# Expert-weight broadcast moved from VectorE shuffles to a DRAM round trip on the SP queue, with the weight and output buffers re-placed

A Trainium2 kernel in raw Bass, reviewed for correctness before it was run.

## The reference

~~~python
import numpy as np
import jax
import jax.numpy as jnp
def _softmax(x, axis=-1):
    return jax.nn.softmax(x, axis=axis)
def _gelu(x):
    return jax.nn.gelu(x, approximate=True)
def _silu(x):
    return jax.nn.silu(x)
def _sigmoid(x):
    return jax.nn.sigmoid(x)
def _layernorm(x, axis=-1, eps=1e-05):
    m = jnp.mean(x, axis=axis, keepdims=True)
    v = jnp.var(x, axis=axis, keepdims=True)
    return (x - m) / jnp.sqrt(v + eps)
def _scatter_add(tgt, idx, src, axis=0):
    return tgt.at[idx].add(src)
def _segment_sum(src, seg, n):
    return jax.ops.segment_sum(src, seg, n)
kernel_name = 'mk_flamingo_gated_d1_seqx_r4_dbfaab'
def setup_inputs(seed: int=0):
    np.random.seed(seed)
    _w = jnp.asarray
    def _rec_inputs():
        import jax
        import jax.numpy as jnp
        _rk = jax.random.key(seed)
        x = -1.394e-06 + 0.9999 * jax.random.normal(jax.random.fold_in(_rk, 1), (16, 256, 256), jnp.float32)
        _lenS = 256 - jax.random.randint(jax.random.fold_in(_rk, 7), (16,), 0, max(1, 256 // 4) + 1, jnp.int32)
        _lenS2 = 120 - jax.random.randint(jax.random.fold_in(_rk, 8), (16,), 0, max(1, 120 // 4) + 1, jnp.int32)
        _ctx_1024P = jax.random.normal(jax.random.fold_in(_rk, 11), (16, 16, 256), jnp.float32)
        _ctx_1024c = jax.random.dirichlet(jax.random.fold_in(_rk, 511), 0.3 * jnp.ones((16,), jnp.float32), (16, 120))
        _ctx_1024t = jnp.einsum('bsk,bkd->bsd', _ctx_1024c, _ctx_1024P)
        _ctx_1024t = _ctx_1024t * jax.lax.rsqrt(jnp.mean(jnp.square(_ctx_1024t)) + 1e-12) * 0.953939
        ctx_1024 = 7.22013e-05 + 1.00017 * (_ctx_1024t + 0.3 * jax.random.normal(jax.random.fold_in(_rk, 611), (16, 120, 256), jnp.float32))
        _g = jax.random.normal(jax.random.fold_in(_rk, 9001), (2, 1), jnp.float32)
        _g = jnp.sign(_g) * jnp.maximum(jnp.abs(_g), 1.0) + (_g == 0) * 1.0
        g_xattn = _g[0]
        g_ffn = _g[1]
        return (x, ctx_1024, g_xattn, g_ffn)
    x, ctx_1024, g_xattn, g_ffn = _rec_inputs()
    def _L0_xattn_setup():
        import jax, jax.numpy as jnp
        import numpy as np
        L_IN, L_OUT = (512, 256)
        D_IN, D_OUT, D_POS = (256, 256, 64)
        B = 4
        EPS = 1e-05
        def _layernorm(x, g, b):
            m = jnp.mean(x, axis=-1, keepdims=True)
            v = jnp.mean(jnp.square(x - m), axis=-1, keepdims=True)
            return (x - m) * jax.lax.rsqrt(v + EPS) * g + b
        def _ffn(x, g, be, W1, b1, W2, b2):
            y = _layernorm(x, g, be)
            y = jax.nn.silu(y @ W1 + b1)
            y = y @ W2 + b2
            return y + x
        key = jax.random.key(seed)
        ks = jax.random.split(key, 24)
        s = lambda k, shp, sc=0.02: jax.random.normal(k, shp, dtype=jnp.float32) * sc
        d = {'z': jax.random.normal(ks[0], (B, L_IN, D_IN), dtype=jnp.float32), 'x': jax.random.normal(ks[1], (B, L_OUT, D_OUT), dtype=jnp.float32), 'pe': jax.random.normal(ks[2], (L_IN, D_POS), dtype=jnp.float32), 'W_in': s(ks[3], (D_IN, D_OUT)), 'b_in': jnp.zeros((D_OUT,), jnp.float32), 'g_ln': jnp.ones((D_OUT,), jnp.float32), 'beta_ln': jnp.zeros((D_OUT,), jnp.float32), 'Wp1': s(ks[4], (D_POS, D_POS + D_OUT)), 'bp1': jnp.zeros((D_POS + D_OUT,), jnp.float32), 'Wp2': s(ks[5], (D_POS + D_OUT, D_OUT)), 'bp2': jnp.zeros((D_OUT,), jnp.float32), 'a': jax.random.normal(ks[6], (1,), dtype=jnp.float32), 'g1': jnp.ones((D_OUT,), jnp.float32), 'be1': jnp.zeros((D_OUT,), jnp.float32), 'W1a': s(ks[7], (D_OUT, 2 * D_OUT)), 'b1a': jnp.zeros((2 * D_OUT,), jnp.float32), 'W1b': s(ks[8], (2 * D_OUT, D_OUT)), 'b1b': jnp.zeros((D_OUT,), jnp.float32), 'g2': jnp.ones((D_OUT,), jnp.float32), 'be2': jnp.zeros((D_OUT,), jnp.float32), 'W2a': s(ks[9], (D_OUT, 2 * D_OUT)), 'b2a': jnp.zeros((2 * D_OUT,), jnp.float32), 'W2b': s(ks[10], (2 * D_OUT, D_OUT)), 'b2b': jnp.zeros((D_OUT,), jnp.float32)}
        return d
    _L0_xattn_all = _L0_xattn_setup()
    _L0_xattn_in = {k: v for k, v in _L0_xattn_all.items() if k in ('pe', 'W_in', 'b_in', 'g_ln', 'beta_ln', 'Wp1', 'bp1', 'Wp2', 'bp2', 'a', 'g1', 'be1', 'W1a', 'b1a', 'W1b', 'b1b', 'g2', 'be2', 'W2a', 'b2a', 'W2b', 'b2b')}
    del _L0_xattn_all
    def _L0_ffn_setup():
        import jax, jax.numpy as jnp
        import numpy as np
        BS, L, D = (4, 512, 256)
        H, E, K = (8, 16, 2)
        HD = D // H
        I = 1024 // H
        key = jax.random.key(seed)
        ks = jax.random.split(key, 10)
        s = lambda k, shp, fan: jax.random.normal(k, shp, jnp.float32) / np.sqrt(fan)
        return {'x': jax.random.normal(ks[0], (BS, L, D), jnp.float32), 'Wm': s(ks[1], (D, D), D), 'bm': jnp.zeros((D,), jnp.float32), 'expert_emb': jax.random.normal(ks[2], (HD, E), jnp.float32), 'W1': s(ks[3], (E, HD, I), HD), 'b1': jnp.zeros((E, I), jnp.float32), 'W2': s(ks[4], (E, I, HD), I), 'b2': jnp.zeros((E, HD), jnp.float32), 'Wo': s(ks[5], (D, D), D), 'bo': jnp.zeros((D,), jnp.float32)}
    _L0_ffn_all = _L0_ffn_setup()
    _L0_ffn_in = {k: v for k, v in _L0_ffn_all.items() if k in ('Wm', 'bm', 'expert_emb', 'W1', 'b1', 'W2', 'b2', 'Wo', 'bo')}
    del _L0_ffn_all
    return {'x': x, 'ctx_1024': ctx_1024, 'g_xattn': g_xattn, 'g_ffn': g_ffn, 'L0_xattn_pe': _L0_xattn_in['pe'], 'L0_xattn_W_in': _L0_xattn_in['W_in'], 'L0_xattn_b_in': _L0_xattn_in['b_in'], 'L0_xattn_g_ln': _L0_xattn_in['g_ln'], 'L0_xattn_beta_ln': _L0_xattn_in['beta_ln'], 'L0_xattn_Wp1': _L0_xattn_in['Wp1'], 'L0_xattn_bp1': _L0_xattn_in['bp1'], 'L0_xattn_Wp2': _L0_xattn_in['Wp2'], 'L0_xattn_bp2': _L0_xattn_in['bp2'], 'L0_xattn_a': _L0_xattn_in['a'], 'L0_xattn_g1': _L0_xattn_in['g1'], 'L0_xattn_be1': _L0_xattn_in['be1'], 'L0_xattn_W1a': _L0_xattn_in['W1a'], 'L0_xattn_b1a': _L0_xattn_in['b1a'], 'L0_xattn_W1b': _L0_xattn_in['W1b'], 'L0_xattn_b1b': _L0_xattn_in['b1b'], 'L0_xattn_g2': _L0_xattn_in['g2'], 'L0_xattn_be2': _L0_xattn_in['be2'], 'L0_xattn_W2a': _L0_xattn_in['W2a'], 'L0_xattn_b2a': _L0_xattn_in['b2a'], 'L0_xattn_W2b': _L0_xattn_in['W2b'], 'L0_xattn_b2b': _L0_xattn_in['b2b'], 'L0_ffn_Wm': _L0_ffn_in['Wm'], 'L0_ffn_bm': _L0_ffn_in['bm'], 'L0_ffn_expert_emb': _L0_ffn_in['expert_emb'], 'L0_ffn_W1': _L0_ffn_in['W1'], 'L0_ffn_b1': _L0_ffn_in['b1'], 'L0_ffn_W2': _L0_ffn_in['W2'], 'L0_ffn_b2': _L0_ffn_in['b2'], 'L0_ffn_Wo': _L0_ffn_in['Wo'], 'L0_ffn_bo': _L0_ffn_in['bo']}
def reference(x, ctx_1024, g_xattn, g_ffn, L0_xattn_pe, L0_xattn_W_in, L0_xattn_b_in, L0_xattn_g_ln, L0_xattn_beta_ln, L0_xattn_Wp1, L0_xattn_bp1, L0_xattn_Wp2, L0_xattn_bp2, L0_xattn_a, L0_xattn_g1, L0_xattn_be1, L0_xattn_W1a, L0_xattn_b1a, L0_xattn_W1b, L0_xattn_b1b, L0_xattn_g2, L0_xattn_be2, L0_xattn_W2a, L0_xattn_b2a, L0_xattn_W2b, L0_xattn_b2b, L0_ffn_Wm, L0_ffn_bm, L0_ffn_expert_emb, L0_ffn_W1, L0_ffn_b1, L0_ffn_W2, L0_ffn_b2, L0_ffn_Wo, L0_ffn_bo):
    import jax
    import jax.numpy as jnp
    def _L0_xattn_ref(z, x, pe, W_in, b_in, g_ln, beta_ln, Wp1, bp1, Wp2, bp2, a, g1, be1, W1a, b1a, W1b, b1b, g2, be2, W2a, b2a, W2b, b2b):
        import jax, jax.numpy as jnp
        import numpy as np
        L_IN, L_OUT = (512, 256)
        D_IN, D_OUT, D_POS = (256, 256, 64)
        B = 4
        EPS = 1e-05
        def _layernorm(x, g, b):
            m = jnp.mean(x, axis=-1, keepdims=True)
            v = jnp.mean(jnp.square(x - m), axis=-1, keepdims=True)
            return (x - m) * jax.lax.rsqrt(v + EPS) * g + b
        def _ffn(x, g, be, W1, b1, W2, b2):
            y = _layernorm(x, g, be)
            y = jax.nn.silu(y @ W1 + b1)
            y = y @ W2 + b2
            return y + x
        L = L_IN
        z = z @ W_in + b_in
        zn = _layernorm(z, g_ln, beta_ln)
        fz = jnp.fft.rfft(zn, n=2 * L, axis=1)
        h = jax.nn.silu(pe @ Wp1 + bp1) @ Wp2 + bp2
        window = jnp.exp(-jnp.arange(L, dtype=jnp.float32) * jnp.exp(a[0]))
        wfh = jnp.fft.rfft(window[:, None] * h, n=2 * L, axis=0)
        cwhz = jnp.fft.irfft(wfh[None] * fz, n=2 * L, axis=1)[:, :L]
        idx = jnp.arange(L_OUT) * L // L_OUT
        dcwhz = cwhz[:, idx]
        xr = _ffn(x, g1, be1, W1a, b1a, W1b, b1b)
        y = xr * dcwhz
        y = _ffn(y, g2, be2, W2a, b2a, W2b, b2b)
        return y
    def _L0_ffn_ref(x, Wm, bm, expert_emb, W1, b1, W2, b2, Wo, bo):
        import jax, jax.numpy as jnp
        import numpy as np
        BS, L, D = (4, 512, 256)
        H, E, K = (8, 16, 2)
        HD = D // H
        I = 1024 // H
        bs, L_, d = x.shape
        h = x @ Wm + bm
        t = h.reshape(bs * L_ * H, HD)
        logits = t @ expert_emb
        w = jax.nn.softmax(logits, axis=-1)
        topw, topi = jax.lax.top_k(w, K)
        hmid = jax.nn.gelu(jnp.einsum('td,edi->tei', t, W1) + b1, approximate=False)
        eo = jnp.einsum('tei,eio->teo', hmid, W2) + b2
        sel = jnp.take_along_axis(eo, topi[:, :, None], axis=1)
        comb = (sel * topw[:, :, None]).sum(axis=1)
        out = comb.reshape(bs, L_, d)
        return out @ Wo + bo
    x = x + jnp.tanh(g_xattn[0]) * _L0_xattn_ref(ctx_1024, _layernorm(x, axis=-1), L0_xattn_pe, L0_xattn_W_in, L0_xattn_b_in, L0_xattn_g_ln, L0_xattn_beta_ln, L0_xattn_Wp1, L0_xattn_bp1, L0_xattn_Wp2, L0_xattn_bp2, L0_xattn_a, L0_xattn_g1, L0_xattn_be1, L0_xattn_W1a, L0_xattn_b1a, L0_xattn_W1b, L0_xattn_b1b, L0_xattn_g2, L0_xattn_be2, L0_xattn_W2a, L0_xattn_b2a, L0_xattn_W2b, L0_xattn_b2b)
    x = x + jnp.tanh(g_ffn[0]) * _L0_ffn_ref(_layernorm(x, axis=-1), L0_ffn_Wm, L0_ffn_bm, L0_ffn_expert_emb, L0_ffn_W1, L0_ffn_b1, L0_ffn_W2, L0_ffn_b2, L0_ffn_Wo, L0_ffn_bo)
    return x
_drawn_inputs = setup_inputs
def setup_inputs(seed=0):
    import zlib
    import numpy as np
    out = dict(_drawn_inputs(seed))
    spreads = {'L0_xattn_b_in': (0.0, 0.337),
     'L0_xattn_g_ln': (1.0, 0.6),
     'L0_xattn_beta_ln': (0.0, 0.8),
     'L0_xattn_bp1': (0.0, 0.552),
     'L0_xattn_bp2': (0.0, 0.1),
     'L0_xattn_g1': (1.0, 0.6),
     'L0_xattn_be1': (0.0, 0.8),
     'L0_xattn_b1a': (0.0, 0.8),
     'L0_xattn_b1b': (0.0, 0.8),
     'L0_xattn_g2': (1.0, 0.6),
     'L0_xattn_be2': (0.0, 1.647),
     'L0_xattn_b2a': (0.0, 0.282),
     'L0_xattn_b2b': (0.0, 0.1),
     'L0_ffn_bm': (0.0, 0.1),
     'L0_ffn_b1': (0.0, 0.298),
     'L0_ffn_b2': (0.0, 0.1),
     'L0_ffn_bo': (0.0, 0.1)}
    factors = {'L0_xattn_pe': 2.863, 'L0_xattn_Wp1': 2.934, 'L0_xattn_W1a': 7.872, 'L0_xattn_W1b': 7.744}
    for name, (base, spread) in spreads.items():
        noise = np.random.default_rng([zlib.crc32(name.encode()), seed]).standard_normal(out[name].shape)
        drawn = base * np.exp(spread * noise) if base else spread * noise
        out[name] = jnp.asarray(drawn.astype(out[name].dtype))
    for name, factor in factors.items():
        out[name] = (out[name] * factor).astype(out[name].dtype)
    return out
~~~

## The kernel before

This version passed the check below.

Parts that the change does not touch are left out, as marked.

~~~python
import itertools
from contextlib import ExitStack
import numpy as np
import concourse.bass as bass
from concourse import mybir
ALU = mybir.AluOpType
ACT = mybir.ActivationFunctionType
AX = mybir.AxisListType
F32 = mybir.dt.float32
F16 = mybir.dt.float16
NB = 8
NC = 32
CH = 8
L = 316
K2 = 60
SL = CH * 256
TR = 5
SC = 64.0
EPS = 1e-5
BIG = -1e30
NH = 3
N = 256
C_G1, C_BE1, C_B1A, C_G2, C_BE2, C_B2A, C_BM = 0, 2, 4, 8, 10, 12, 16
C_BP1, C_BP2, C_A, C_GX, C_GF, C_B2 = 18, 21, 23, 24, 25, 26
C_N = 42
R_BIN, R_GLN, R_BLN, R_B1B, R_B2B, R_BO = range(6)
THREE = ("hh", "hl", "lh")
UPTO = {2: 5, 3: 9, 4: 13, 5: 17, 6: 21, 7: 25, 8: 32}
WT_AT = {10: 5, 25: 6, 41: 7}
LG_AT = 26
def turn2(b):
    return 8 if b == 0 else 7 + 2 * b
def turn3(b):
    return 10 + 2 * b if b < 7 else 23
def chunks(s):
    return range(UPTO.get(s - 1, 0), UPTO.get(s, 0))
# ... lines 37 to 48 left out
def output_uses():
    out = []
    for n in range(N + 1):
# ... lines 52 to 55 left out
        if n >= 1:
            out.append(("down", n - 1))
        if n >= 32 and n % 32 in (4, 7, 10, 13):
            out.append(("fin", 4 * (n // 32 - 1) + (n % 32 - 4) // 3))
    return out + [("fin", 28 + t) for t in range(4)]
def flamingo_kernel(nc, xd, ctxT, peT, wp1, wp2, win, w1a, w1b, w2a, w2b, wm, wo,
                    ew1, ew2, eb, cols, rows, ident, ramp, tvec, ones, out):
    with ExitStack() as ctx:
        def sb(name, cols_, dt=F32):
            return ctx.enter_context(nc.sbuf_tensor(name, [128, cols_], dt))
        def sem(name):
            return ctx.enter_context(nc.semaphore(name))
        XR = sb("XR", 8192)
        DC = sb("DC", 8192)
        RA = sb("RA", 16384)
        WK = sb("WK", 11264)
        W1 = {h: sb("W1" + h, 2048, F16) for h in "hl"}
        W2 = {h: sb("W2" + h, 2048, F16) for h in "hl"}
        WM = {h: sb("WM" + h, 512, F16) for h in "hl"}
        WO = {h: sb("WO" + h, 512, F16) for h in "hl"}
        EB = {h: sb("EB" + h, 64, F16) for h in "hl"}
        EW1 = sb("EW1", 2048, F16)
        EW2 = sb("EW2", 512)
        CV = sb("CV", C_N)
        BR = sb("BR", 512, F16)
        RB = sb("RB", 256)
        ON = sb("ON", 128, F16)
        ID = sb("ID", 128)
        RMP = sb("RMP", 512)
        SM = sb("SM", 512)
        PT = ctx.enter_context(nc.psum_tensor("PT", [128, 1024], F32))
        PA = ctx.enter_context(nc.psum_tensor("PA", [128, 2048], F32))
        PB = ctx.enter_context(nc.psum_tensor("PB", [128, 1024], F32))
        wpd = nc.dram_tensor("wpd", [2, 2, 256 * L], F16, kind="Internal")
        RZ = W2["l"][:, 0:1536].bitcast(F32)
        RVS = WK[0:33, 10240:10752]
        GX, GF, GXS, GFS = SM[:, 2:3], SM[:, 3:4], SM[:, 4:5], SM[:, 5:6]
        XS = [WK[:, 1024 * i:1024 * i + 1024] for i in range(2)]
        hid = RA[:, 2112:3648]
        wnd = RA[:, 3648:4160]
        whf = RA[:, 4160:6688].rearrange("p (k a n) -> p k a n", k=2, a=2)[:, :, :, 0:L]
        whs = {h: RA[:, 6688 + 632 * i:6688 + 632 * (i + 1)].bitcast(F16).rearrange("p (k a n) -> p k a n", k=2, a=2)
               for i, h in enumerate("hl")}
        ZH = RA[:, 10240:12288].bitcast(F16).rearrange("p (b d) -> p b d", b=16)
        ZL = RA[:, 12288:14336].bitcast(F16).rearrange("p (b d) -> p b d", b=16)
        zf = DC[:, 3840:7936]
        zst, zmv = SM[:, 16:112], SM[:, 112:144]
        zr, nm = SM[:, 144:160], SM[:, 304:320]
        zf3 = zf[0:120].rearrange("p (b n) -> p b n", b=16)
        XN0 = [RA[:, 14336:15360], RA[:, 15360:16384], WK[:, 10240:11264]]
        XN = WK[:, 2048:3072]
        XT = [{h: WK[:, 3072 + 1024 * i + 512 * j:3072 + 1024 * i + 512 * j + 512].bitcast(F16)
               for j, h in enumerate("hl")} for i in range(2)]
        XF = [WK[:, 5120 + 512 * k:5632 + 512 * k] for k in range(2)]
        S = {h: WK[:, 6144 + 1024 * j:6144 + 1024 * j + 1024].bitcast(F16) for j, h in enumerate("hl")}
        SF = [WK[:, 8192 + 512 * i:8192 + 512 * i + 512] for i in range(4)]
        SMX = WK[:, 10240:11264]
        CO = [RMP, EW2]
        WSP = DC
        DC4 = DC[:, :].rearrange("p (b h d) -> p h d b", b=16, h=2)
        CS, CF = PT[:, 0:512], PT[:, 512:1024]
        TS = RA[:, :].bitcast(F16).rearrange("p (h n) -> p h n", h=8)
        SXA = W1["h"][:, :].bitcast(F32)
        SXB = W1["l"][:, :].bitcast(F32)
        RX, RQ, RF = SXA[:, 512:1024], SXB[:, 0:512], SXB[:, 512:1024]
        RD, RG, WH = SXA[:, 0:512], SMX[:, 0:512], SMX[:, 512:1024]
        rm, rs_, rm2, rr, rm0 = (SM[:, 320 + 32 * i:352 + 32 * i] for i in range(5))
        HB = [WK[:, 2048 * i:2048 * i + 2048] for i in range(NH)]
        WB = [WK[:, 6144 + 512 * i:6144 + 512 * i + 512] for i in range(2)] + [
            DC[:, 1024 * i + 512:1024 * i + 1024] for i in (2, 3)]
        PR = [WK[:, 7168:7680], WK[:, 7680:8192], DC[:, 4608:5120]]
        AC = [WK[:, 8192 + 512 * i:8192 + 512 * i + 512] for i in range(2)]
        CM = {h: WK[:, 9216 + 512 * j:9216 + 512 * j + 512].bitcast(F16) for j, h in enumerate("hl")}
        OB = [DC[:, 1024 * i + 512:1024 * i + 1024] for i in range(2)]
        PRE = [PA[:, 0:1024], PA[:, 1024:2048], PT[:, :]]
        pt_list = transposer_uses()
        pt_at = {u: i for i, u in enumerate(pt_list)}
        po_list = output_uses()
        po_at = {u: i for i, u in enumerate(po_list)}
        def pt(kind, i, k):
            if kind == "turn" and i < NB:
                return PA[:, 512 * k:512 * k + 512]
            i = pt_at[kind, i, k] % 2
            return PT[:, 512 * i:512 * i + 512]
        def po(*use):
            i = po_at[use] % 2
            return PB[:, 512 * i:512 * i + 512]
        def row(i):
            return RZ[:, 256 * i:256 * i + 256]
        def col(i):
            return CV[:, i:i + 1]
        def slot(c):
            return RA[:, (c % TR) * SL:(c % TR + 1) * SL].bitcast(F16)
        def heads_of(b):
            return {h: WSP[:, 1024 * b + 512 * j:1024 * b + 512 * j + 512].bitcast(F16) for j, h in enumerate("hl")}
        def iteration(n):
            return n // 32, n // 16 % 2, n % 16
        l_x = [[sem(f"l_x{k}{i}") for i in range(2)] for k in range(2)]
        l_h, l_cv, l_w1a, l_h2, l_id, l_z = (sem("l_" + n) for n in ("h", "cv", "w1a", "h2", "id", "z"))
        l_rv, l_w1, l_w2, l_w3, l_one, l_bo = (sem("l_" + n) for n in ("rv", "w1", "w2", "w3", "one", "bo"))
        s_wp = sem("s_wp")
        l_T = [sem(f"l_T{i}") for i in range(TR)]
        s_ts = [sem(f"s_ts{b}") for b in range(NB)]
        s_out = [sem(f"s_out{u}") for u in range(2)]
        p_hid, p_tap, p_ctx, p_turn, p_l1, p_l2 = (sem("p_" + n) for n in ("hid", "tap", "ctx", "turn", "l1", "l2"))
        p_conv, p_flip, p_head, p_lg, p_wt = (sem("p_" + n) for n in ("conv", "flip", "head", "lg", "wt"))
        p_up, p_down, p_fin = (sem("p_" + n) for n in ("up", "down", "fin"))
        a_tanh, a_w1h, a_hid, a_ea, a_wnd, a_br = (sem("a_" + n) for n in ("tanh", "w1h", "hid", "ea", "wnd", "br"))
        a_zn, a_zh, a_w2h, a_wm, a_wo, a_eb, a_ew = (sem("a_" + n) for n in ("zn", "zh", "w2h", "wm", "wo", "eb", "ew"))
        a_hi, a_turn, a_silu, a_co, a_hh, a_head = (sem("a_" + n) for n in ("hi", "turn", "silu", "co", "hh", "head"))
        a_exp, a_wt, a_gelu = (sem("a_" + n) for n in ("exp", "wt", "gelu"))
        v_gs, v_w1l, v_ea, v_tap, v_whs, v_ctx = (sem("v_" + n) for n in ("gs", "w1l", "ea", "tap", "whs", "ctx"))
        v_zst, v_zag, v_zep, v_znm, v_zn, v_zgb = (sem("v_" + n) for n in ("zst", "zag", "zep", "znm", "zn", "zgb"))
        v_zl, v_dc, v_x0, v_cs = (sem("v_" + n) for n in ("zl", "dc", "x0", "cs"))
        v_rv, v_br, v_w2l, v_wm, v_wo, v_eb, v_ew = (sem("v_" + n) for n in ("rv", "br", "w2l", "wm", "wo", "eb", "ew"))
        v_st, v_ag, v_ep, v_nm = (sem("v_" + n) for n in ("st", "ag", "ep", "nm"))
        v_out, v_gate, v_sum, v_max, v_rd, v_rt = (sem("v_" + n) for n in ("out", "gate", "sum", "max", "rd", "rt"))
        v_sh, v_mul, v_cm, v_fin = (sem("v_" + n) for n in ("sh", "mul", "cm", "fin"))
        g_half, g_zero, g_one, g_zpow, g_pow = (sem("g_" + n) for n in ("half", "zero", "one", "zpow", "pow"))
        g_lo, g_slo, g_gate, g_hlo = (sem("g_" + n) for n in ("lo", "slo", "gate", "hlo"))
        g_bo, g_xo, g_ac, g_cm = (sem("g_" + n) for n in ("bo", "xo", "ac", "cm"))
        def pt_freed(kind, i, k):
            return {"turn": (a_turn, 2 * i + k + 1), "conv": (a_co, i + 1), "flip": (v_dc, i + 1),
                    "head": (a_head, 2 * i + k + 1), "wt": (a_wt, i + 1)}[kind]
        def po_freed(kind, i):
            return {"down": (v_mul, i + 1), "fin": (v_fin, i + 1), "wt": (a_wt, i + 1), "lg": (v_rd, i + 1)}[kind]
        def xt_freed(t):
            if t < 8:
                return p_l1, 4 * t + 4
            for b in range(NB):
                if t == turn2(b):
                    return p_l1, 4 * (8 + b) + 4
                if t == turn3(b):
                    return p_head, 2 * b + 2
        def gated(b):
            return (v_gate, b + 1) if b < 2 else (g_gate, b - 1)
        def summed(n):
            b, g, e = iteration(n)
            return (g_ac, 15 * (n // 16) + e) if e else (v_mul, n + 1)
        def ew_mixed():
            return v_ew, 2
        def sync_program(sp):
# ... lines 198 to 200 left out
            def load_T(c):
                if c < TR:
                    sp.wait_ge(s_wp, 64)
                else:
                    sp.wait_ge(p_conv, c - TR + 1)
                for a in range(2):
                    for i in range(2):
                        src = bass.AP(tensor=wpd, offset=(2 * a + i) * 256 * L + c * CH * L, ap=[[1, K2], [L, CH], [1, 256]])
                        sp.dma_start(slot(c)[a * K2:(a + 1) * K2, i * SL:(i + 1) * SL].rearrange("p (d n) -> p d n", n=256),
                                     src).then_inc(l_T[c % TR], 16)
            def by_part(w):
                return w.rearrange("(k p) n -> p k n", p=128)
# ... lines 213 to 218 left out
            sp.dma_start(RA[:, 1600:2112], tvec).then_inc(l_h2, 16)
            sp.dma_start(DC[:, 0:3840], ctxT).then_inc(l_z, 16)
            sp.dma_start(XR[:, 7168:7680], by_part(win)).then_inc(l_z, 16)
            sp.dma_start(RZ[:, :], rows[:, 0:768]).then_inc(l_z, 16)
# ... lines 223 to 227 left out
            for i, h in enumerate("hl"):
                sp.wait_ge(v_whs, i + 1)
                for a in range(2):
                    sp.dma_start(wpd.ap()[a, i, :].rearrange("(k p n) -> p k n", k=2, n=L),
                                 whs[h][:, :, a, :]).then_inc(s_wp, 16)
            sp.wait_ge(v_x0, 1)
# ... lines 234 to 253 left out
                    for b in range(2):
                        sp.wait_ge(v_x0, 7 + b)
                        load_x(1, b)
            sp.wait_ge(p_conv, NC)
            sp.wait_ge(v_out, NB)
            sp.dma_start(TS[96:98, :, :], ones.rearrange("p (h n) -> p h n", h=8)).then_inc(l_one, 16)
            sp.wait_ge(p_flip, NC)
            sp.dma_start(EW2[:, :], ew2).then_inc(l_w3, 16)
            sp.dma_start(RMP[:, :], ramp).then_inc(l_w3, 16)
            def spread_heads(b):
                ht = heads_of(b)
                sp.wait_ge(a_hh, 2 * b + 2)
                sp.wait_ge(g_hlo, 2 * b + 2)
                for q in range(4):
                    for r in range(3):
                        sp.dma_start(TS[32 * r:32 * r + 32, q:8:4, 512 * b:512 * b + 512],
                                     ht["hhl"[r]][32 * q:32 * q + 32, :].rearrange("p (g n) -> p g n", g=2)).then_inc(s_ts[b], 16)
            for s in range(NB):
                if s >= 1 and s + 1 < NB:
                    sp.wait_ge(v_out, 8 + s)
                    load_x(1, s + 1)
                if s >= 2:
                    spread_heads(s - 2)
            spread_heads(6)
            spread_heads(7)
            for b in range(NB):
                for u in range(2):
                    sp.wait_ge(v_fin, 4 * b + 2 * u + 2)
                    r0 = 512 * b + 256 * u
                    sp.dma_start(out[r0:r0 + 256, :].rearrange("(t p) n -> p t n", p=128),
                                 OB[u].rearrange("p (t n) -> p t n", t=2)).then_inc(s_out[u], 16)
            for u in range(2):
                sp.wait_ge(s_out[u], 16 * NB)
        def tensor_program(pe):
            def take_pt(*use):
                i = pt_at[use]
                if i >= 2:
                    pe.wait_ge(*pt_freed(*pt_list[i - 2]))
                return pt(*use)
            def take_po(*use):
                i = po_at[use]
                if i >= 2:
                    pe.wait_ge(*po_freed(*po_list[i - 2]))
                return po(*use)
            def taps_hidden():
                pe.wait_ge(l_h, 32)
                for n in range(3):
                    m = 128 if n < 2 else 64
                    pe.matmul(PA[0:m, 512 * n:512 * n + 512], RA[0:64, 512 + 128 * n:512 + 128 * n + m], RA[0:64, 0:512],
                              start=True, stop=True).then_inc(p_hid, 1)
            def taps(d):
                pe.wait_ge(a_hid, 3)
                pe.wait_ge(l_h2, 48)
                for k in range(3):
                    m = 128 if k < 2 else 64
                    a = pe.matmul(PB[:, 512 * d:512 * d + 512], RA[0:m, 832 + 256 * k + 128 * d:832 + 256 * k + 128 * d + 128],
                                  hid[0:m, 512 * k:512 * k + 512], start=(k == 0), stop=(k == 2))
                a.then_inc(p_tap, 1)
            def context(p):
                q0 = 2 * (p % 2)
                pe.wait_ge(l_z, 48)
                if p < 2:
                    pe.wait_ge(a_hid, 3)
                else:
                    pe.wait_ge(v_ctx, p - 1)
                for b in range(4):
                    bb = 4 * p + b
                    for k in range(2):
                        a = pe.matmul(PA[0:120, 512 * q0 + 256 * b:512 * q0 + 256 * b + 256],
                                      DC[:, 1920 * k + 120 * bb:1920 * k + 120 * bb + 120],
                                      XR[:, 7168 + 256 * k:7168 + 256 * k + 256], start=(k == 0), stop=(k == 1))
                a.then_inc(p_ctx, 1)
            def turn(t, src):
                for k in range(2):
                    if t >= NB:
                        bank = take_pt("turn", t, k)
                    else:
                        bank = pt("turn", t, k)
                        if t:
                            pe.wait_ge(a_silu, 4 * (t - 1) + k + 1)
                    for i in range(4):
                        a = pe.transpose(bank[:, 128 * i:128 * i + 128], src[:, 256 * i + 128 * k:256 * i + 128 * k + 128], ID[:, :])
                    a.then_inc(p_turn, 1)
            def layer1(j, t, w):
                pe.wait_ge(a_hi, 2 * t + 2)
                pe.wait_ge(g_lo, 2 * t + 2)
                xt = XT[t % 2]
                for n in range(4):
                    pa = PA[:, 512 * n:512 * n + 512]
                    if j and (n > 1 or j >= NB):
                        pe.wait_ge(a_silu, 4 * (j - 1) + n + 1)
                    for i, (k, (a, b)) in enumerate((k, ab) for k in range(2) for ab in THREE):
# ... lines 346 to 348 left out
            def layer2(j, w):
                pe.wait_ge(g_slo, 4 * j + 4)
                for t in range(4):
                    o = PB[:, 256 * t:256 * t + 256]
                    pe.matmul(o, ON[0:33, :], BR[0:33, 256 * (j // NB):256 * (j // NB) + 256], start=True, stop=False)
                    for i, (k, (a, b)) in enumerate((k, ab) for k in range(4) for ab in THREE):
                        m = pe.matmul(o, S[b][:, 512 * k + 128 * t:512 * k + 128 * t + 128],
                                      w[a][:, 1024 + 256 * k:1024 + 256 * k + 256],
                                      start=False, stop=(i == 11))
                m.then_inc(p_l2, 1)
            def conv(c):
                s = slot(c)
# ... lines 361 to 386 left out
            def heads(b):
                t = turn3(b)
                xt = XT[t % 2]
                pe.wait_ge(a_hi, 2 * t + 2)
                pe.wait_ge(g_lo, 2 * t + 2)
                for g in range(2):
                    bank = take_pt("head", b, g)
# ... lines 394 to 397 left out
            def logits(b, p):
                ht = heads_of(b)
                pe.wait_ge(a_hh, 2 * b + 2)
                pe.wait_ge(g_hlo, 2 * b + 2)
                for t in range(4):
                    for g in range(2):
                        for j, (a, bb) in enumerate(THREE):
                            m = pe.matmul(p[:, 128 * t:128 * t + 128].rearrange("p (q g e) -> p q g e", q=4, g=2)[:, :, g, :],
                                          ht[bb][:, 512 * g + 128 * t:512 * g + 128 * t + 128], EB[a][:, :],
                                          start=(j == 0), stop=(j == 2))
                m.then_inc(p_lg, 1)
            def weights_turned(b, bank):
                pe.wait_ge(v_rt, 14 * b + 14)
# ... lines 411 to 424 left out
            for s in range(1, NB + 1):
# ... lines 426 to 428 left out
                if s == 1:
# ... lines 430 to 432 left out
                    pe.wait_ge(g_one, 1)
                else:
                    pe.wait_ge(v_out, s - 1)
                layer2(s - 1, W1)
# ... lines 437 to 440 left out
            for s in range(NB):
# ... lines 442 to 462 left out
                if s >= 1:
                    pe.wait_ge(v_nm, turn3(s - 1) + 1)
                    turn(turn3(s - 1), WSP[:, 1024 * (s - 1):1024 * s])
            def up(k):
                n, p = divmod(k, 2)
                b, g, e = iteration(n)
                if k >= 3:
                    pe.wait_ge(a_gelu, k - 2)
                elif k == 2:
                    pe.wait_ge(a_head, 16)
                if p == 0 and g == 0 and e == 0:
                    pe.wait_ge(s_ts[b], 192)
                if k == 0:
# ... lines 476 to 485 left out
                m.then_inc(p_up, 1)
            def down(n):
                b, g, e = iteration(n)
                hb = HB[n % NH]
                o = take_po("down", n)
                if n >= N - 2:
                    pe.wait_ge(a_gelu, 2 * n + 2)
# ... lines 493 to 496 left out
            def finish(b, t):
                pf = take_po("fin", 4 * b + t)[:, 0:256]
                pe.wait_ge(g_cm, 2 * b + 2)
                for i, (g, (a, bb)) in enumerate((g, ab) for g in range(2) for ab in THREE):
# ... lines 501 to 532 left out
        def vector_program(ve):
            def split_lo(w, hi, lo, done):
                ve.scalar_tensor_tensor(out=lo, in0=w, scalar=SC, in1=hi, op0=ALU.mult, op1=ALU.subtract).then_inc(done, 1)
            def place(i):
                o = 160 + 48 * (i % 3)
                return SM[:, o:o + 24], SM[:, o + 24:o + 32], SM[:, o + 32:o + 36]
            def norm_stats(i, src):
                sm, mv, rs = place(i)
                for t in range(4):
# ... lines 542 to 549 left out
            def norm_eps(i):
                sm, mv, rs = place(i)
                ve.wait_ge(v_ag, i + 1)
                ve.tensor_scalar(rs, mv[:, 1:8:2], EPS, None, ALU.add).then_inc(v_ep, 1)
            def apply(src, dst, mv, rs, done):
                for t in range(4):
                    a = ve.tensor_scalar(dst[:, 256 * t:256 * t + 256], src[:, 256 * t:256 * t + 256],
                                         mv[:, 2 * t:2 * t + 1], rs[:, t:t + 1], ALU.subtract, ALU.mult)
                a.then_inc(done, 1)
            def norm_apply(i, src, dst):
                sm, mv, rs = place(i)
                ve.wait_ge(g_pow, i + 1)
# ... lines 562 to 582 left out
            def gated_norm(b, step):
# ... lines 584 to 591 left out
                else:
                    ve.wait_ge(p_turn, 2 * turn2(b - 1) + 2 if b else 16)
                    norm_apply(i, src, XN)
            def third_norm(b, step):
# ... lines 596 to 649 left out
            def first_out(b):
                ve.wait_ge(p_l2, b + 1)
                if b == 0:
                    ve.wait_ge(v_x0, b + 1)
# ... lines 654 to 665 left out
            def gate(b):
                xr = XR[:, 1024 * b:1024 * b + 1024]
                ve.wait_ge(v_out, b + 1)
                ve.wait_ge(v_dc, NC)
                ve.tensor_tensor(xr, xr, DC[:, 1024 * b:1024 * b + 1024], ALU.mult).then_inc(v_gate, 1)
            def second_sum(b):
                xs = XS[b % 2]
# ... lines 673 to 675 left out
            def second_out(b):
                ve.wait_ge(p_l2, 9 + b)
                ve.wait_ge(v_sum, b + 1)
                ve.scalar_tensor_tensor(out=XR[:, 1024 * b:1024 * b + 1024], in0=PB[:, :], scalar=GXS, in1=XS[b % 2],
                                        op0=ALU.mult, op1=ALU.add).then_inc(v_out, 1)
            def g16(ap):
                return ap.rearrange("p (a e) -> p a e", e=16)
            def b16(ap):
                return ap.unsqueeze(2).broadcast_to([128, 32, 16])
            def less_max(b, p):
                ve.wait_ge(p_lg, b + 1)
                ve.tensor_reduce(rm0, g16(p), AX.X, ALU.max).then_inc(v_max, 1)
                ve.wait_ge(v_max, b + 1)
# ... lines 689 to 692 left out
            def route(b, i):
                v = 14 * b
                if i == 0:
                    ve.wait_ge(v_rd, b + 1)
                    if b:
                        ve.wait_ge(v_rt, v)
                    else:
                        ve.wait_ge(l_w3, 32)
                    m = ve.scalar_tensor_tensor(out=RQ, in0=RD, scalar=0.0, in1=RMP[:, :], op0=ALU.is_equal, op1=ALU.mult)
# ... lines 702 to 734 left out
                elif i == 12:
                    ve.wait_ge(v_rt, v + 12)
                    m = ve.tensor_tensor(RF, RF, RG, ALU.add)
                else:
                    ve.wait_ge(v_rt, v + 13)
                    if b:
# ... lines 741 to 829 left out
            for s in range(NB):
# ... lines 831 to 833 left out
                if s >= 1:
                    second_out(s - 1)
                r = iter(range(4, 14) if s >= 3 else ())
                third = iter(range(4) if s else ())
                gn = iter(range(4) if s + 1 < NB else ())
                for ch in "rlrlnlrnrnlrn" + "e" + "r" * 10:
                    if ch == "r":
                        for i in itertools.islice(r, 1):
                            route(s - 3, i)
                    elif ch == "l":
                        for i in itertools.islice(third, 1):
                            third_norm(s - 1, i)
                    elif ch == "n":
                        for i in itertools.islice(gn, 1):
                            gated_norm(s + 1, i)
                    elif s >= 2:
                        less_max(s - 2, PB[:, 0:512])
                second_sum(s)
            second_out(7)
            for i in range(3):
                third_norm(7, i)
            route(5, 0)
            route(5, 1)
            third_norm(7, 3)
            route(5, 2)
            route(5, 3)
            less_max(6, PB[:, 0:512])
            def spread(n):
                b, g, e = iteration(n)
                if n % 32 == 0:
                    ve.wait_ge(a_wt, b + 1)
                if n == 0:
                    ve.wait_ge(g_hlo, 16)
                    ve.wait_ge(g_lo, 48)
                    ve.wait_ge(p_l2, 16)
                    ve.wait_ge(p_lg, 7)
                ve.stream_shuffle(WB[n % 4], WSP[:, 1024 * b:1024 * b + 512], [16 * g + e] * 32).then_inc(v_sh, 1)
            def down(n):
                b, g, e = iteration(n)
                dst = PR[n % 3] if e else AC[g]
                ve.wait_ge(p_down, n + 1)
                ve.wait_ge(v_sh, n + 1)
                if e == 0 and b:
                    ve.wait_ge(g_cm, 2 * (b - 1) + g + 1)
                elif e and n > 3:
                    m = n - 3 if (n - 3) % 16 else n - 4
                    ve.wait_ge(*summed(m))
                ve.scalar_tensor_tensor(out=dst, in0=po("down", n), scalar=col(C_B2 + e), in1=WB[n % 4],
                                        op0=ALU.add, op1=ALU.mult).then_inc(v_mul, 1)
                if e == 15:
                    ve.wait_ge(*summed(n))
                    if g == 0 and b:
                        ve.wait_ge(p_fin, 4 * b)
                    ve.tensor_copy(CM["h"][:, 512 * g:512 * g + 512], AC[g]).then_inc(v_cm, 1)
            def finish(b, t):
                u = t // 2
                ve.wait_ge(p_fin, 4 * b + t + 1)
                ve.wait_ge(g_xo, 4 * b + t + 1)
                if t % 2 == 0 and b:
                    ve.wait_ge(s_out[u], 16 * b)
                ve.scalar_tensor_tensor(
                    out=OB[u][:, 256 * (t % 2):256 * (t % 2) + 256], in0=po("fin", 4 * b + t)[:, 0:256], scalar=GFS,
                    in1=XR[:, 1024 * b + 256 * t:1024 * b + 256 * t + 256], op0=ALU.mult, op1=ALU.add).then_inc(v_fin, 1)
            spread(0)
            for n in range(N + 1):
                if n < 10:
                    route(5, n + 4)
                elif 11 <= n < 25:
                    route(6, n - 11)
                elif n == LG_AT:
                    less_max(7, po("lg", 7))
                elif 27 <= n < 41:
                    route(7, n - 27)
                if n >= 1:
                    down(n - 1)
                if n + 1 < N:
                    spread(n + 1)
                if n >= 32 and n % 32 in (4, 7, 10, 13):
                    finish(n // 32 - 1, (n % 32 - 4) // 3)
            for t in range(4):
                finish(NB - 1, t)
        def scalar_program(ac):
            def split_hi(w, hi, done):
                ac.activation(hi, w, ACT.Copy, scale=SC).then_inc(done, 1)
            def turn(t, gcol, bcol):
                for k in range(2):
                    bank = pt("turn", t, k)
                    aff = dict(func=ACT.Copy) if gcol is None else dict(func=ACT.Identity, scale=col(gcol + k), bias=col(bcol + k))
                    ac.wait_ge(p_turn, 2 * t + k + 1)
                    if k == 0 and t >= 2:
                        ac.wait_ge(*xt_freed(t - 2))
                    ac.activation(XT[t % 2]["h"][:, 512 * k:512 * k + 512], bank, **aff).then_inc(a_hi, 1)
                    if t:
                        ac.wait_ge(g_lo, 2 * t + k - 1)
                    ac.activation(XF[k], bank, **aff).then_inc(a_turn, 1)
            def layer1(j, bcol):
                for n in range(4):
                    pa = PA[:, 512 * n:512 * n + 512]
                    ac.wait_ge(p_l1, 4 * j + n + 1)
                    if j and n == 0:
                        ac.wait_ge(p_l2, j)
                    ac.activation(S["h"][:, 512 * n:512 * n + 512], pa, ACT.Silu, scale=1.0 / SC, bias=col(bcol + n))
                    if j:
                        ac.wait_ge(g_slo, 4 * j + n - 3)
                    if j >= 10 and n >= 2:
                        ac.wait_ge(g_hlo, 2 * (j - 10) + n - 1)
                    ac.activation(SF[n], pa, ACT.Silu, scale=1.0 / SC, bias=col(bcol + n)).then_inc(a_silu, 1)
            def conv_sums(c):
                ac.wait_ge(p_conv, c + 1)
# ... lines 943 to 945 left out
            def heads(b):
                ht = heads_of(b)
                for g in range(2):
                    bank = pt("head", b, g)
                    ac.wait_ge(p_head, 2 * b + g + 1)
                    ac.activation(ht["h"][:, 512 * g:512 * g + 512], bank, ACT.Identity, scale=1.0 / SC,
                                  bias=col(C_BM + g)).then_inc(a_hh, 1)
                    if b < 7:
                        ac.wait_ge(g_slo, 4 * min(9 + b, 15) + 3 + g)
                    else:
                        ac.wait_ge(g_hlo, 13 + g)
                    ac.activation(SF[2 + g], bank, ACT.Identity, scale=1.0 / SC, bias=col(C_BM + g)).then_inc(a_head, 1)
            def exp(b):
                ac.wait_ge(v_rd, b + 1)
# ... lines 960 to 962 left out
            def weights(b, bank):
                ac.wait_ge(p_wt, b + 1)
                ac.wait_ge(s_ts[b], 192)
                ac.activation(WSP[:, 1024 * b:1024 * b + 512], bank, ACT.Copy).then_inc(a_wt, 1)
            ac.wait_ge(l_cv, 16)
            ac.activation(SM[:, 2:4], CV[:, C_GX:C_GX + 2], ACT.Tanh).then_inc(a_tanh, 1)
            for n in range(3):
                m = 128 if n < 2 else 64
                ac.wait_ge(p_hid, n + 1)
                ac.activation(hid[0:m, 512 * n:512 * n + 512], PA[0:m, 512 * n:512 * n + 512], ACT.Silu,
                              bias=CV[0:m, C_BP1 + n:C_BP1 + n + 1]).then_inc(a_hid, 1)
            ac.activation(SM[:, 0:1], col(C_A), ACT.Exp).then_inc(a_ea, 1)
            ac.wait_ge(v_ea, 1)
            ac.wait_ge(l_h2, 48)
# ... lines 977 to 1033 left out
            def gelu(k):
# ... lines 1035 to 1038 left out
                elif k == 2:
                    ac.wait_ge(g_lo, 48)
                    ac.wait_ge(p_head, 16)
                ac.activation(HB[n % NH][:, 1024 * p:1024 * p + 1024], PRE[k % 3], ACT.Gelu, scale=1.0 / SC).then_inc(a_gelu, 1)
# ... lines 1043 to 1049 left out
            for n in range(N + 1):
                if n in WT_AT:
                    weights(WT_AT[n], po("wt", WT_AT[n]))
                if n == 11:
                    exp(6)
# ... lines 1055 to 1059 left out
        def pool_program(po_):
            def power(i):
                o, n = 160 + 48 * (i % 3) + 32, 8 if i < NB else 4
                po_.wait_ge(v_ep, i + 1)
                po_.tensor_tensor(SM[:, o:o + n], SM[:, o:o + n], SM[:, 6:7].broadcast_to([128, n]), ALU.pow).then_inc(g_pow, 1)
            def turn_lo(t):
                for k in range(2):
                    hi, lo = (XT[t % 2][h][:, 512 * k:512 * k + 512] for h in "hl")
                    po_.wait_ge(a_turn, 2 * t + k + 1)
                    po_.tensor_tensor(lo, XF[k], hi, ALU.subtract).then_inc(g_lo, 1)
            def layer1_lo(j):
                for n in range(4):
                    sh, sl = (S[h][:, 512 * n:512 * n + 512] for h in "hl")
                    po_.wait_ge(a_silu, 4 * j + n + 1)
                    po_.tensor_tensor(sl, SF[n], sh, ALU.subtract).then_inc(g_slo, 1)
            def add_row(x):
                x = x.rearrange("p (t n) -> p t n", n=256)
                return po_.tensor_tensor(x, x, RB[:, :].unsqueeze(1).broadcast_to(list(x.shape)), ALU.add)
            def heads_lo(b):
                ht = heads_of(b)
                for g in range(2):
                    po_.wait_ge(a_head, 2 * b + g + 1)
                    po_.tensor_tensor(ht["l"][:, 512 * g:512 * g + 512], SF[2 + g], ht["h"][:, 512 * g:512 * g + 512],
                                      ALU.subtract).then_inc(g_hlo, 1)
            def gate(b):
                xr = XR[:, 1024 * b:1024 * b + 1024]
                po_.wait_ge(v_out, b + 1)
                po_.wait_ge(v_dc, NC)
                po_.tensor_tensor(xr, xr, DC[:, 1024 * b:1024 * b + 1024], ALU.mult).then_inc(g_gate, 1)
            po_.memset(SM[:, 6:7], -0.5).then_inc(g_half, 1)
            po_.memset(whf, 0.0).then_inc(g_zero, 1)
# ... lines 1091 to 1125 left out
            for n in range(N + 1):
                if n == 2:
                    po_.wait_ge(l_bo, 16)
                    po_.wait_ge(a_tanh, 1)
                    po_.tensor_scalar(RB[:, :], RB[:, :], GF, None, ALU.mult).then_inc(g_bo, 1)
                if n < N and n % 32 in (14, 18, 22, 26):
                    b, t = n // 32, (n % 32 - 14) // 4
                    if n == 14:
# ... lines 1134 to 1136 left out
                if n >= 1:
                    m = n - 1
                    b, g, e = iteration(m)
                    if e:
                        po_.wait_ge(v_mul, m + 1)
                        if e > 1:
                            po_.wait_ge(*summed(m - 1))
                        po_.tensor_tensor(AC[g], AC[g], PR[m % 3], ALU.add).then_inc(g_ac, 1)
                    if e == 15:
                        hi, lo = (CM[h][:, 512 * g:512 * g + 512] for h in "hl")
                        po_.wait_ge(v_cm, 2 * b + g + 1)
                        po_.tensor_tensor(lo, AC[g], hi, ALU.subtract).then_inc(g_cm, 1)
        block = ctx.enter_context(nc.Block())
# ... lines 1150 to 1164 left out
def kernel(**inputs):
# ... lines 1166 to 1169 left out
    X, F = "L0_xattn_", "L0_ffn_"
# ... lines 1171 to 1178 left out
    cols = np.concatenate([
        byp(a[X + "g1"]), byp(a[X + "be1"]), byp(a[X + "b1a"]), byp(a[X + "g2"]), byp(a[X + "be2"]),
        byp(a[X + "b2a"]), byp(a[F + "bm"]), byp(bp1), byp(a[X + "bp2"]), one(a[X + "a"]),
        one(a["g_xattn"]), one(a["g_ffn"]), np.tile(a[F + "b2"].T, (4, 1))], axis=1)
# ... lines 1183 to 1188 left out
    ew1 = np.concatenate([np.tile(a[F + "W1"].transpose(1, 0, 2).reshape(32, 2048), (3, 1)),
                          np.tile(a[F + "b1"].reshape(1, 2048), (2, 1))])
    ew2 = a[F + "W2"].transpose(1, 0, 2).reshape(128, 512)
    ramp = np.broadcast_to(np.tile(np.arange(16, 0, -1, dtype=f32), 32)[None, :], (128, 512))
# ... lines 1193 to 1202 left out
    for name, v in ins:
        v = np.ascontiguousarray(v)
        arrays[f"in_{name}"] = v
        args.append(nc.dram_tensor(f"in_{name}", v.shape, _mybir.dt.from_np(v.dtype), kind="ExternalInput").ap())
    args.append(nc.dram_tensor("out_0", (4096, 256), _mybir.dt.float32, kind="ExternalOutput").ap())
# ... lines 1208 to 1211 left out
~~~

## The change

The routed expert weights of each block have to be repeated over the 32 partitions of a quadrant before they scale the expert outputs. This version takes that work off VectorE. Each block's turned weights are stored once to a DRAM scratch tensor `wtd`, and SP then loads them back with a zero-stride source, two experts per load, into a ring of four `WB` slots in `DC`. The output staging `OB` moves into the old shuffle space in `WK`, and the stores are interleaved with the weight loads so that SP keeps ahead of VectorE.

~~~diff
--- before.py
+++ after.py
@@ -86,8 +86,9 @@
         PT = ctx.enter_context(nc.psum_tensor("PT", [128, 1024], F32))
         PA = ctx.enter_context(nc.psum_tensor("PA", [128, 2048], F32))
         PB = ctx.enter_context(nc.psum_tensor("PB", [128, 1024], F32))
         wpd = nc.dram_tensor("wpd", [2, 2, 256 * L], F16, kind="Internal")
+        wtd = nc.dram_tensor("wtd", [NB, 128, 512], F32, kind="Internal")
         RZ = W2["l"][:, 0:1536].bitcast(F32)
         RVS = WK[0:33, 10240:10752]
         GX, GF, GXS, GFS = SM[:, 2:3], SM[:, 3:4], SM[:, 4:5], SM[:, 5:6]
         XS = [WK[:, 1024 * i:1024 * i + 1024] for i in range(2)]
@@ -120,14 +121,13 @@
         RX, RQ, RF = SXA[:, 512:1024], SXB[:, 0:512], SXB[:, 512:1024]
         RD, RG, WH = SXA[:, 0:512], SMX[:, 0:512], SMX[:, 512:1024]
         rm, rs_, rm2, rr, rm0 = (SM[:, 320 + 32 * i:352 + 32 * i] for i in range(5))
         HB = [WK[:, 2048 * i:2048 * i + 2048] for i in range(NH)]
-        WB = [WK[:, 6144 + 512 * i:6144 + 512 * i + 512] for i in range(2)] + [
-            DC[:, 1024 * i + 512:1024 * i + 1024] for i in (2, 3)]
+        WB = [DC[:, 1024 * i:1024 * i + 1024] for i in range(4)]
         PR = [WK[:, 7168:7680], WK[:, 7680:8192], DC[:, 4608:5120]]
         AC = [WK[:, 8192 + 512 * i:8192 + 512 * i + 512] for i in range(2)]
         CM = {h: WK[:, 9216 + 512 * j:9216 + 512 * j + 512].bitcast(F16) for j, h in enumerate("hl")}
-        OB = [DC[:, 1024 * i + 512:1024 * i + 1024] for i in range(2)]
+        OB = [WK[:, 6144 + 512 * i:6144 + 512 * i + 512] for i in range(2)]
         PRE = [PA[:, 0:1024], PA[:, 1024:2048], PT[:, :]]
         pt_list = transposer_uses()
         pt_at = {u: i for i, u in enumerate(pt_list)}
         po_list = output_uses()
@@ -156,8 +156,10 @@
         s_wp = sem("s_wp")
         l_T = [sem(f"l_T{i}") for i in range(TR)]
         s_ts = [sem(f"s_ts{b}") for b in range(NB)]
         s_out = [sem(f"s_out{u}") for u in range(2)]
+        s_wt = sem("s_wt")
+        l_wb = [sem(f"l_wb{i}") for i in range(4)]
         p_hid, p_tap, p_ctx, p_turn, p_l1, p_l2 = (sem("p_" + n) for n in ("hid", "tap", "ctx", "turn", "l1", "l2"))
         p_conv, p_flip, p_head, p_lg, p_wt = (sem("p_" + n) for n in ("conv", "flip", "head", "lg", "wt"))
         p_up, p_down, p_fin = (sem("p_" + n) for n in ("up", "down", "fin"))
         a_tanh, a_w1h, a_hid, a_ea, a_wnd, a_br = (sem("a_" + n) for n in ("tanh", "w1h", "hid", "ea", "wnd", "br"))
@@ -169,9 +171,9 @@
         v_zl, v_dc, v_x0, v_cs = (sem("v_" + n) for n in ("zl", "dc", "x0", "cs"))
         v_rv, v_br, v_w2l, v_wm, v_wo, v_eb, v_ew = (sem("v_" + n) for n in ("rv", "br", "w2l", "wm", "wo", "eb", "ew"))
         v_st, v_ag, v_ep, v_nm = (sem("v_" + n) for n in ("st", "ag", "ep", "nm"))
         v_out, v_gate, v_sum, v_max, v_rd, v_rt = (sem("v_" + n) for n in ("out", "gate", "sum", "max", "rd", "rt"))
-        v_sh, v_mul, v_cm, v_fin = (sem("v_" + n) for n in ("sh", "mul", "cm", "fin"))
+        v_mul, v_cm, v_fin = (sem("v_" + n) for n in ("mul", "cm", "fin"))
         g_half, g_zero, g_one, g_zpow, g_pow = (sem("g_" + n) for n in ("half", "zero", "one", "zpow", "pow"))
         g_lo, g_slo, g_gate, g_hlo = (sem("g_" + n) for n in ("lo", "slo", "gate", "hlo"))
         g_bo, g_xo, g_ac, g_cm = (sem("g_" + n) for n in ("bo", "xo", "ac", "cm"))
         def pt_freed(kind, i, k):
@@ -274,15 +276,43 @@
                     load_x(1, s + 1)
                 if s >= 2:
                     spread_heads(s - 2)
             spread_heads(6)
+            def keep_weights(b):
+                sp.wait_ge(a_wt, b + 1)
+                sp.dma_start(wtd.ap()[b, :, :], WSP[:, 1024 * b:1024 * b + 512]).then_inc(s_wt, 16)
+            def spread_weights(m):
+                b, g, e = iteration(2 * m)
+                if m < 4:
+                    sp.wait_ge(s_wt, 16 * (m + 1))
+                else:
+                    sp.wait_ge(v_mul, 2 * m - 6)
+                    if e == 0 and g == 0:
+                        sp.wait_ge(s_wt, 16 * (b + 1))
+                for q in range(4):
+                    src = bass.AP(tensor=wtd, offset=(128 * b + 32 * q + 16 * g + e) * 512, ap=[[0, 32], [512, 2], [1, 512]])
+                    sp.dma_start(WB[m % 4][32 * q:32 * q + 32, :].rearrange("p (e n) -> p e n", e=2), src).then_inc(l_wb[m % 4], 16)
+            def store(b, u):
+                sp.wait_ge(v_fin, 4 * b + 2 * u + 2)
+                r0 = 512 * b + 256 * u
+                sp.dma_start(out[r0:r0 + 256, :].rearrange("(t p) n -> p t n", p=128),
+                             OB[u].rearrange("p (t n) -> p t n", t=2)).then_inc(s_out[u], 16)
+            for b in range(4):
+                keep_weights(b)
+            for m in range(3):
+                spread_weights(m)
             spread_heads(7)
-            for b in range(NB):
-                for u in range(2):
-                    sp.wait_ge(v_fin, 4 * b + 2 * u + 2)
-                    r0 = 512 * b + 256 * u
-                    sp.dma_start(out[r0:r0 + 256, :].rearrange("(t p) n -> p t n", p=128),
-                                 OB[u].rearrange("p (t n) -> p t n", t=2)).then_inc(s_out[u], 16)
+            spread_weights(3)
+            keep_weights(4)
+            for n in range(0, N, 2):
+                if n // 2 + 4 < N // 2:
+                    spread_weights(n // 2 + 4)
+                if n in (12, 28, 44):
+                    keep_weights(5 + n // 16)
+                if n >= 32 and n % 32 in (8, 14):
+                    store(n // 32 - 1, n % 32 // 14)
+            for u in range(2):
+                store(NB - 1, u)
             for u in range(2):
                 sp.wait_ge(s_out[u], 16 * NB)
         def tensor_program(pe):
             def take_pt(*use):
@@ -857,29 +887,24 @@
             third_norm(7, 3)
             route(5, 2)
             route(5, 3)
             less_max(6, PB[:, 0:512])
-            def spread(n):
-                b, g, e = iteration(n)
-                if n % 32 == 0:
-                    ve.wait_ge(a_wt, b + 1)
-                if n == 0:
-                    ve.wait_ge(g_hlo, 16)
-                    ve.wait_ge(g_lo, 48)
-                    ve.wait_ge(p_l2, 16)
-                    ve.wait_ge(p_lg, 7)
-                ve.stream_shuffle(WB[n % 4], WSP[:, 1024 * b:1024 * b + 512], [16 * g + e] * 32).then_inc(v_sh, 1)
             def down(n):
                 b, g, e = iteration(n)
                 dst = PR[n % 3] if e else AC[g]
                 ve.wait_ge(p_down, n + 1)
-                ve.wait_ge(v_sh, n + 1)
+                if n % 2 == 0:
+                    ve.wait_ge(l_wb[n // 2 % 4], 64 * (n // 8 + 1))
+                if n == 0:
+                    ve.wait_ge(g_hlo, 16)
+                    ve.wait_ge(g_lo, 48)
                 if e == 0 and b:
                     ve.wait_ge(g_cm, 2 * (b - 1) + g + 1)
                 elif e and n > 3:
                     m = n - 3 if (n - 3) % 16 else n - 4
                     ve.wait_ge(*summed(m))
-                ve.scalar_tensor_tensor(out=dst, in0=po("down", n), scalar=col(C_B2 + e), in1=WB[n % 4],
+                ve.scalar_tensor_tensor(out=dst, in0=po("down", n), scalar=col(C_B2 + e),
+                                        in1=WB[n // 2 % 4][:, 512 * (n % 2):512 * (n % 2) + 512],
                                         op0=ALU.add, op1=ALU.mult).then_inc(v_mul, 1)
                 if e == 15:
                     ve.wait_ge(*summed(n))
                     if g == 0 and b:
@@ -893,9 +918,8 @@
                     ve.wait_ge(s_out[u], 16 * b)
                 ve.scalar_tensor_tensor(
                     out=OB[u][:, 256 * (t % 2):256 * (t % 2) + 256], in0=po("fin", 4 * b + t)[:, 0:256], scalar=GFS,
                     in1=XR[:, 1024 * b + 256 * t:1024 * b + 256 * t + 256], op0=ALU.mult, op1=ALU.add).then_inc(v_fin, 1)
-            spread(0)
             for n in range(N + 1):
                 if n < 10:
                     route(5, n + 4)
                 elif 11 <= n < 25:
@@ -905,10 +929,8 @@
                 elif 27 <= n < 41:
                     route(7, n - 27)
                 if n >= 1:
                     down(n - 1)
-                if n + 1 < N:
-                    spread(n + 1)
                 if n >= 32 and n % 32 in (4, 7, 10, 13):
                     finish(n // 32 - 1, (n % 32 - 4) // 3)
             for t in range(4):
                 finish(NB - 1, t)
~~~

## The check

The check is the build for the chip, then a run in the instruction-level simulator with its race detector on. The run must end, and the outputs must be finite and agree with the reference within bounds. The ways it can end:

A. it passes
B. a data race: two accesses to the same memory (SBUF, PSUM or DRAM) that nothing orders, a PSUM bank conflict among them
C. a semaphore race: a wait that different increments can meet, or an increment or clear that is not ordered with a wait and can change what the wait sees
D. deadlock or hang: instructions wait on each other for ever, whether the build finds the cycle, the simulator stops, or the run times out
E. NaN or inf turns up in an output or on the way
F. wrong values: finite, but they differ from the reference by more than the check allows
G. a read of memory that was never written or still holds another tile's data, or an access out of bounds
H. the build refuses the kernel: no space, an operand or instruction that the hardware rules do not allow, or a check of the builder such as low-precision accumulation
I. the chip stops the program with an error

## The review, before the run

**`s_wt`, the new store semaphore.** SP runs `for b in range(4): keep_weights(b)`. Each call waits only for `a_wt >= b + 1` and then issues a DMA with `.then_inc(s_wt, 16)`. Nothing waits for one store before the next is issued, so up to four stores are in flight on one semaphore.

`spread_weights(m)` for `m < 4` then does `sp.wait_ge(s_wt, 16 * (m + 1))`, that is 16, 32, 48 and 64.
- Only 64 (m=3) needs all four stores, since `keep_weights(4)` is issued later.
- The wait for 16 is meant to prove that store 0 landed. Any of the four stores, or a mix of their per-engine increments, can bring the value to 16.
- The Trainium skill's page "DMA: Bandwidth & Descriptors" says DMAs from one issuing engine do not complete in FIFO order. It asks for one semaphore per in-flight slot.

Two accesses rest on these waits.
- `spread_weights(0)` reads `wtd[0]`, which store 0 writes.
- `WB[m]` is `DC[:, 1024*m:1024*m+1024]`. That covers `WSP[:, 1024*m:1024*m+512]`, which store m is still reading.

The pattern returns at m=64, as far as the partial count goes. `s_wt >= 80` is tested after stores 5, 6 and 7 were issued at n=12, 28 and 44, and none of stores 4 to 7 has been waited for singly.

The rest of the kernel avoids this. `s_wp` is waited at its full 64 and `l_z` at its full 48. `s_ts` has one semaphore per block, and `l_T` one per slot. `s_out[u]` never has two stores outstanding.

**`l_wb`.** Four DMAs of 16 give 64 per trip. VectorE waits `64 * (n // 8 + 1)` on slot `n // 2 % 4`, which matches m//4+1 trips. The next load into a slot is issued only after `v_mul >= 2*m - 6`, past VectorE's wait, so trips do not mix. Safe.

**`WB` reuse.** Slot m%4 was last read by iterations 2m-8 and 2m-7, and `v_mul = 2m-6` counts both. Safe.

**Old contents of `DC[0:4096]`.** SP has `a_wt >= 4` before the first load. `weights(b)` waits `s_ts[b] >= 192` and `p_wt`. `weights_turned(b)` follows the routing, and so follows `logits(b)`. The head readers are finished.

**Dropped VectorE waits.** `second_out(7)` already waits `p_l2 >= 16`, and `less_max(6)` waits `p_lg >= 7`. `g_hlo >= 16` and `g_lo >= 48` moved to `down(0)`, before the first write of `AC`. The two routing steps now ahead of them use the same buffers as in earlier blocks. Safe.

**`OB` in `WK[6144:7168]`.** This was `S["h"]`. Its last readers are layer 2 on PE and the low-part subtraction on Pool. `p_l2 >= 16` covers both, because layer 2 waits `g_slo`. `finish` keeps its `s_out[u] >= 16 * b` wait.

**Deadlock.** At n, SP waits at most for `v_mul >= n + 2`, which needs loads only up to m=n/2.
- `keep_weights(5)`, `(6)` and `(7)` come at n=12, 28 and 44, after ScalarE's 10, 25 and 41.
- The stores at n%32 = 8 and 14 follow the finishes at 4, 7, 10 and 13.
- `spread_heads(7)` waits on nothing that the later loads feed.

No cycle found.

**Indices.** The source row is `128*b + 32*q + 16*g + e` with `[[0, 32], [512, 2], [1, 512]]`. That is the old shuffle mask `[16 * g + e] * 32` per quadrant, for experts e and e+1. `iteration(2 * m)` always gives an even e, so the pair never crosses a group. VectorE's half `512 * (n % 2)` agrees.

**Build, values.** There is no new SBUF, and the net gain is four semaphores, for about 122 in all. `v_sh` is gone, and no visible line still uses it. The copies keep fp32, so the numerics do not change.

**Least trust:** the partial waits on `s_wt` in `spread_weights` for m = 0, 1 and 2. The main way to a pass is a detector that takes one queue's DMAs as completing in order.

A 0.25, B 0.09, C 0.58, D 0.02, E 0.01, F 0.01, G 0.01, H 0.02, I 0.01

Forecast: C

## The result

The version failed with a semaphore race.

~~~text
SemaphoreRace: SP (I-14535) waits for semaphore $132 s_wt >= 16, which can be met by SP (I-14527) (incremented it to 16) and also by SP (I-14533) (incremented it to 64): on hardware the wait may pass after either.
~~~

## The repair

A later version passed the same check. Against the failing version:

~~~diff
--- before.py
+++ after.py
@@ -151,19 +151,19 @@
         def iteration(n):
             return n // 32, n // 16 % 2, n % 16
         l_x = [[sem(f"l_x{k}{i}") for i in range(2)] for k in range(2)]
         l_h, l_cv, l_w1a, l_h2, l_id, l_z = (sem("l_" + n) for n in ("h", "cv", "w1a", "h2", "id", "z"))
         l_rv, l_w1, l_w2, l_w3, l_one, l_bo = (sem("l_" + n) for n in ("rv", "w1", "w2", "w3", "one", "bo"))
         s_wp = sem("s_wp")
         l_T = [sem(f"l_T{i}") for i in range(TR)]
         s_ts = [sem(f"s_ts{b}") for b in range(NB)]
         s_out = [sem(f"s_out{u}") for u in range(2)]
-        s_wt = sem("s_wt")
+        s_wt = [sem(f"s_wt{b}") for b in range(NB)]
         l_wb = [sem(f"l_wb{i}") for i in range(4)]
         p_hid, p_tap, p_ctx, p_turn, p_l1, p_l2 = (sem("p_" + n) for n in ("hid", "tap", "ctx", "turn", "l1", "l2"))
         p_conv, p_flip, p_head, p_lg, p_wt = (sem("p_" + n) for n in ("conv", "flip", "head", "lg", "wt"))
         p_up, p_down, p_fin = (sem("p_" + n) for n in ("up", "down", "fin"))
         a_tanh, a_w1h, a_hid, a_ea, a_wnd, a_br = (sem("a_" + n) for n in ("tanh", "w1h", "hid", "ea", "wnd", "br"))
         a_zn, a_zh, a_w2h, a_wm, a_wo, a_eb, a_ew = (sem("a_" + n) for n in ("zn", "zh", "w2h", "wm", "wo", "eb", "ew"))
         a_hi, a_turn, a_silu, a_co, a_hh, a_head = (sem("a_" + n) for n in ("hi", "turn", "silu", "co", "hh", "head"))
         a_exp, a_wt, a_gelu = (sem("a_" + n) for n in ("exp", "wt", "gelu"))
         v_gs, v_w1l, v_ea, v_tap, v_whs, v_ctx = (sem("v_" + n) for n in ("gs", "w1l", "ea", "tap", "whs", "ctx"))
@@ -273,27 +273,27 @@
             for s in range(NB):
                 if s >= 1 and s + 1 < NB:
                     sp.wait_ge(v_out, 8 + s)
                     load_x(1, s + 1)
                 if s >= 2:
                     spread_heads(s - 2)
             spread_heads(6)
             def keep_weights(b):
                 sp.wait_ge(a_wt, b + 1)
-                sp.dma_start(wtd.ap()[b, :, :], WSP[:, 1024 * b:1024 * b + 512]).then_inc(s_wt, 16)
+                sp.dma_start(wtd.ap()[b, :, :], WSP[:, 1024 * b:1024 * b + 512]).then_inc(s_wt[b], 16)
             def spread_weights(m):
                 b, g, e = iteration(2 * m)
                 if m < 4:
-                    sp.wait_ge(s_wt, 16 * (m + 1))
+                    sp.wait_ge(s_wt[m], 16)
                 else:
                     sp.wait_ge(v_mul, 2 * m - 6)
                     if e == 0 and g == 0:
-                        sp.wait_ge(s_wt, 16 * (b + 1))
+                        sp.wait_ge(s_wt[b], 16)
                 for q in range(4):
                     src = bass.AP(tensor=wtd, offset=(128 * b + 32 * q + 16 * g + e) * 512, ap=[[0, 32], [512, 2], [1, 512]])
                     sp.dma_start(WB[m % 4][32 * q:32 * q + 32, :].rearrange("p (e n) -> p e n", e=2), src).then_inc(l_wb[m % 4], 16)
             def store(b, u):
                 sp.wait_ge(v_fin, 4 * b + 2 * u + 2)
                 r0 = 512 * b + 256 * u
                 sp.dma_start(out[r0:r0 + 256, :].rearrange("(t p) n -> p t n", p=128),
                              OB[u].rearrange("p (t n) -> p t n", t=2)).then_inc(s_out[u], 16)
             for b in range(4):
~~~

## Why

**The lines at fault.** `s_wt = sem("s_wt")` is one semaphore for eight stores. `keep_weights(b)` waits for `a_wt` and issues `.then_inc(s_wt, 16)`. The loop `for b in range(4): keep_weights(b)` issues four stores, and nothing between them waits for an earlier one to land. The partial counts follow in `spread_weights`: `sp.wait_ge(s_wt, 16 * (m + 1))`.

**How the message comes about.** `s_wt >= 16` occurs only at m = 0, because every later wait on `s_wt` asks for 32 or more. So I-14535 is the wait in `spread_weights(0)`. In the reported counts, I-14527 raised the semaphore to 16 and I-14533 raised it to 64. With 16 per store, these are stores 0 and 3. All four stores are issued before the wait on SP, and nothing orders their completions. The total on offer is 64, so a count of 16 does not say which store supplied it. The tool names store 3 as the other one that may meet the wait.

**What the wait had to protect.** The first load reads `wtd[0]`, which store 0 writes. It also writes `DC[:, 0:1024]`, which covers the `WSP[:, 0:512]` that store 0 is still reading. Passing on another store's increments leaves both unordered.

**The other waits.**
- m = 1 and m = 2 ask for 32 and 48 out of 64 and have the same fault.
- m = 3 asks for 64. Only four stores are issued by then, so that wait is sound.
- m = 16, 32 and 48 ask for 32, 48 and 64, which SP has already passed.
- m = 64, 80 and 96 are issued at n = 120, 152 and 184 and ask for 80, 96 and 112.
- m = 112 asks for 128 and is sound.

The run reported only the wait at m = 0. That the waits at m = 1 and 2 share its fault follows from the same arithmetic; whether the tool would report them was not run.

**The repair.** `s_wt = [sem(f"s_wt{b}") for b in range(NB)]` gives each store its own semaphore, and `.then_inc(s_wt[b], 16)` makes store b its only incrementer. A wait for 16 then means that all of store b has landed. For m < 4, `sp.wait_ge(s_wt[m], 16)` keeps the load off `DC` slot m until store m has read it. The load also needs `wtd[0]`, and SP already passed `s_wt[0]` at m = 0. For the first load of a later block, `sp.wait_ge(s_wt[b], 16)` proves that `wtd[b]` is written.

All four changed lines belong together, and they cure the fault rather than quieten the check. The `l_wb` counts, the new places of `WB` and `OB`, the broadcast source and the interleaved stores are unchanged in the passing version, so none of them caused the report.

**A smaller repair (not run).** Waiting for the full 64 before the first load, and for the full 128 at m = 64, would also cure it by this arithmetic, since every other wait on `s_wt` then asks for a count that SP has already passed.

**Not settled.** The evidence does not show whether the race detector would also have reported the accesses to `wtd` or `DC`, or whether the failing version's simulated values were right.

## On a chip

Yes, it could do harm on a chip. By the Trainium skill's page "DMA: Bandwidth & Descriptors", DMAs from one issuing engine need not complete in order, and with two in flight on one semaphore a wait can pass early on the later one's increments, with stale data observed on trn2. Here, by the code, a load could then read rows of `wtd` not yet written, or overwrite `WSP` columns that a store is still reading; this kernel was not run on a chip.

## The review in hindsight

The forecast was right and for the right reason. The deciding step was to count the stores in flight against the first wait: "Any of the four stores, or a mix of their per-engine increments, can bring the value to 16." The tool's message pairs that same wait with stores 0 and 3. The review also saw that the wait for 64 at m = 3 is sound, and it set `s_wt` beside `s_wp`, `l_z`, `s_ts` and `l_T`, which are waited at their full count or split up.

One small gap: "The pattern returns at m=64" stops there, while m = 80 (waiting for 96) and m = 96 (waiting for 112) ask for partial counts too. The 0.09 on a data race fits the unordered accesses to `wtd` and `DC`, which follow from the same waits. The 0.25 was on a pass, for which the review named a detector that takes one queue's DMAs as completing in order. The places it closed as safe (`l_wb`, `WB` reuse, `OB`, indices, SP's order) stand unchanged in the version that passed.

## What to carry to other kernels

When a change puts several DMAs on one semaphore, add up all the increments that may have been issued before each wait. A wait for less than that sum does not prove that one particular DMA has landed, unless an earlier wait already proved it, even when one engine issues them all in order. Give each DMA in flight its own semaphore, as the repair does, or wait for the full sum. Look for the same pattern late in the loop, where stores issued early meet waits many trips later.
